# A change to a kernel

A Trainium2 kernel in raw Bass. Each change is traced through the code before it is run; then its result is given, and at the end why.

## The inputs

From the reference program:

~~~python
kernel_name = 'mk_conv_attn_hybrid_d2_conv_nhwc256_r4_748602'
~~~

The reference program's inputs, by name, type and shape:

~~~text
x: float32 [8, 16, 16, 64]
L0_conv_om_kernel: float32 [3, 3, 64, 27]
L0_conv_om_bias: float32 [27]
L0_conv_kernel: float32 [576, 64]
L0_conv_bias: float32 [1, 1, 1, 64]
L1_attn_ln_gamma: float32 [64]
L1_attn_ln_beta: float32 [64]
L1_attn_f_in_proj_w: float32 [256, 64]
L1_attn_f_conv_w: float32 [128, 1, 4]
L1_attn_f_conv_b: float32 [128]
L1_attn_f_x_proj_w: float32 [48, 128]
L1_attn_f_dt_proj_w: float32 [128, 16]
L1_attn_f_dt_proj_b: float32 [128]
L1_attn_f_A_log: float32 [128, 16]
L1_attn_f_D: float32 [128]
L1_attn_f_out_proj_w: float32 [64, 128]
L1_attn_b_in_proj_w: float32 [256, 64]
L1_attn_b_conv_w: float32 [128, 1, 4]
L1_attn_b_conv_b: float32 [128]
L1_attn_b_x_proj_w: float32 [48, 128]
L1_attn_b_dt_proj_w: float32 [128, 16]
L1_attn_b_dt_proj_b: float32 [128]
L1_attn_b_A_log: float32 [128, 16]
L1_attn_b_D: float32 [128]
L1_attn_b_out_proj_w: float32 [64, 128]
L1_ffn_W_gat: float32 [64, 16]
L1_ffn_att_src: float32 [4, 4]
L1_ffn_att_dst: float32 [4, 4]
L1_ffn_b_gat: float32 [16]
L1_ffn_ln_gamma: float32 [16]
L1_ffn_ln_beta: float32 [16]
L1_ffn_W1: float32 [4, 64, 128]
L1_ffn_b1: float32 [4, 128]
L1_ffn_W2: float32 [4, 128, 64]
L1_ffn_b2: float32 [4, 64]
L1_ffn_edge_index: int32 [2, 262144]
~~~

## The kernel

This version passes the check below. Parts that the changes do not touch are left out, as marked.

~~~python
from contextlib import ExitStack
import concourse.bass as bass
from concourse import mybir
P = 128
BATCH, HEIGHT, WIDTH, C = 8, 16, 16, 64
SEQ = HEIGHT * WIDTH
T = BATCH * SEQ
NT = T // P
K2 = 9
OM = 3 * K2
DI, DS, DTR, TAPS = 128, 16, 16, 4
SEQP = SEQ + 2 * (TAPS - 1)
HALF = T // 2
EDGES = 262144
EPP = EDGES // P
LAST = T - 1
HI, LO = 32, 64
HCH = 296
CHUNKS = [(e, min(HCH, EPP - e)) for e in range(0, EPP, HCH)]
CAP = 56
W = 56
ROUNDS = CAP // 8
OMQ = 4
TPQ = NT // OMQ
POOL_TAPS = 5
NPO = T // P
W_AT = (0, 10, 26, 44, W)
WCH = len(W_AT) - 1
WC_MAX = max(b - a for a, b in zip(W_AT, W_AT[1:]))
DVE_NODES = 11
HEADS, EXP = 4, 4
HE = HEADS * EXP
ROW = HE + HEADS
HID = 2 * C
LW = 32
BIG = 1.0e30
LEFT_COLUMN = 8 + (P // LW) * 33
LEFT_ROUND = 4 + 8 * LEFT_COLUMN
# ... lines 39 to 41 left out
ALU = mybir.AluOpType
ACT = mybir.ActivationFunctionType
AX = mybir.AxisListType.X
class Link:
    def __init__(self, eng, sem):
        self.eng, self.sem, self.n = eng, sem, 0
    def __call__(self, ins):
        self.go(ins)
        self.wait()
    def go(self, ins):
        self.n += 1
        ins.then_inc(self.sem, 1)
    def wait(self):
        self.eng.wait_ge(self.sem, self.n)
def program(nc, a, out):
    with ExitStack() as ctx:
        def sb(name, shape, dt=F32):
            return ctx.enter_context(nc.sbuf_tensor(name, shape, dt))
        def sem(name):
            return ctx.enter_context(nc.semaphore(name))
        ps = ctx.enter_context(nc.psum_tensor("ps", [P, 8, 512], F32))
        def banks(lo, n, parts=P):
            return ps[0:parts, lo:lo + n, :].rearrange("p b n -> p (b n)")
        class Arena:
            def __init__(self, name, words):
                self.mem, self.words, self.top = sb(name, [P, words]), words, 0
            def __call__(self, n, dt=F32, parts=P):
                lo, words = self.top, n if dt != BF16 else (n + 1) // 2
                self.top += words
                assert self.top <= self.words, self.top
                v = self.mem[0:parts, lo:lo + words]
                return v if dt == F32 else v.bitcast(dt)
        ident = sb("ident", [P, P])
        ones_f = sb("ones_f", [1, P])
        iota_pi = sb("iota_pi", [P, 1], I32)
        pi_tmp = sb("pi_tmp", [P, 2], I32)
        ph = sb("ph", [P, 1])
        pl = sb("pl", [P, 1])
        pf = sb("pf", [P, 1])
        iota_y = sb("iota_y", [P, 2, K2 * HEIGHT])
        iota_x = sb("iota_x", [P, K2, WIDTH])
        pairmat = sb("pairmat", [P, P])
        iota_n = sb("iota_n", [P, P], BF16)
# ... lines 85 to 90 left out
        b_om = sb("b_om", [OM, 1])
        w_cv = sb("w_cv", [C, K2, C])
        b_cv = sb("b_cv", [1, C])
        in_w = [sb(f"in_w{d}", [P, 2 * DI]) for d in range(2)]
        w_tap = [sb(f"w_tap{d}", [P, TAPS // 2, DI]) for d in range(2)]
# ... lines 96 to 118 left out
        om = sb("om", [P, NT, OM])
        msk = sb("msk", [P, NT, K2])
        lns = sb("lns", [P, 6, NT])
        keys = sb("keys", [P, EPP + CAP])
# ... lines 123 to 168 left out
        one_lo = ar(LO * HCH, BF16).rearrange("p (v e) -> p v e", v=LO)
        s_buf = [ar(K2 * SEQ).rearrange("p (k y x) -> p k y x", k=K2, x=WIDTH)]
        s_t = [ar(2 * K2 * P).rearrange("p (n q) -> p n q", n=2 * K2) for _ in range(2)]
        xk = [ar(2 * K2 * C).rearrange("p (t n) -> p t n", t=2) for _ in range(2)]
        wy = ar(NT * K2 * HEIGHT).rearrange("p (t k y) -> p t k y", t=NT, k=K2)
        ar.top = 0
        src_i = ar(EPP, I32)
# ... lines 176 to 180 left out
        x_dup = ar(NT * 2 * C).rearrange("p (t r c) -> p t r c", t=NT, r=2)
        om_t = s_t[1].rearrange("p n q -> p (n q)")[0:OM, 0:T]
        ar.top = 0
        xnt = ar(BATCH * SEQP).rearrange("p (b s) -> p b s", b=BATCH)
# ... lines 185 to 219 left out
        def chunk_products(wc):
            return prod[:, 0:HE * NPO * wc].rearrange("p (h x j w) -> p h x j w", h=HEADS, x=EXP, j=NPO)
        def chunk_weights(wc):
            return e_c[:, 0:HEADS * NPO * wc].rearrange("p (h j w) -> p h j w", h=HEADS, j=NPO)
# ... lines 224 to 233 left out
        xc = br(T, parts=C).rearrange("p (b q) -> p b q", b=BATCH)
        wx = br(NT * K2 * WIDTH).rearrange("p (t k x) -> p t k x", t=NT, k=K2)
        xn2 = wx.rearrange("p t k x -> p (t k x)")[:, 0:NT * 2 * C].rearrange("p (t r c) -> p t r c", t=NT, r=2)
        s2_at = br.top
        s_buf.append(br(K2 * SEQ).rearrange("p (k y x) -> p k y x", k=K2, x=WIDTH))
        s_rows = [b.rearrange("p k y x -> p k (y x)") for b in s_buf]
        br.top = s2_at
        own1 = br(CAP * P, BF16).rearrange("p (c q) -> p c q", c=CAP)
# ... lines 242 to 250 left out
        res_d = nc.dram_tensor("res_scratch", [T, C], F32).ap()
        tab_d = nc.dram_tensor("node_rows", [T, ROW], F32).ap()
        cnt_d = nc.dram_tensor("hist_scratch", [4, T], F32).ap()
        left_d = nc.dram_tensor("left_scratch", [1, P * (ROW + 1)], F32).ap()
        names = """x_in edge_in wconv_in gb_in wmamba_in cw_in wffn_in att_in pool_step xdup_in ident_ready const_ready dve_step act_step
            xt_ready stats_ready pair_ready var_ready std_ready gn_ready xhat_ready xhat2_ready xc_ready
            omt_psum omt_ready om_ready om_read off_ready abs_step wx_ready
            hat_ready s_ready s2_ready st_psum st_ready xk_psum xk_ready conv_out t1_ready
            onehot_ready onehot_used hist_ready hist_out hist_back
            ln_var ln_std res_ready res_out res_back xn_ready xn2_ready xnt_psum xnt_ready taps_ready
# ... lines 261 to 269 left out
        PRE = ("f_", "b_")
        edge_v = a["edges"].rearrange("r (p e) -> r p e", p=P)
        @block.sync
        def _(sp):
# ... lines 274 to 281 left out
            sp.dma_start(w_cv[:], a["kernel"].rearrange("(k c) n -> c k n", c=C)).then_inc(s["wconv_in"], 16)
            sp.dma_start(b_cv[:], a["bias"]).then_inc(s["wconv_in"], 16)
            sp.dma_start(src_i, edge_v[0]).then_inc(s["edge_in"], 16)
            sp.dma_start(dst_i, edge_v[1]).then_inc(s["edge_in"], 16)
# ... lines 286 to 329 left out
        def _(g):
            k = Link(g, s["pool_step"])
            k(g.memset(ident[:], 0.0))
            k(g.affine_select(out=ident[:], in_=ident[:], compare_op=ALU.not_equal, fill=1.0, base=0,
                              pattern=[[-1, P]], channel_multiplier=1))
            g.sem_inc(s["ident_ready"], 1)
            k(g.memset(ones_f[:], 1.0))
            k(g.memset(ones_b[:], 1.0))
            k(g.memset(pairmat[:], 0.5))
# ... lines 339 to 345 left out
            for i2 in range(2):
                k(g.iota(iota_y[:, i2, :], pattern=[[1, 3], [0, 3], [-1, HEIGHT]], base=8 * i2 - 1, channel_multiplier=0,
                         allow_small_or_imprecise_dtypes=True))
            k(g.iota(iota_x[:], pattern=[[0, 3], [1, 3], [-1, WIDTH]], base=-1, channel_multiplier=0,
                     allow_small_or_imprecise_dtypes=True))
            k(g.iota(iota_n[:], pattern=[[1, P]], base=0, channel_multiplier=0, allow_small_or_imprecise_dtypes=True))
            k(g.iota(iota_j[:], pattern=[[1, NPO]], base=0, channel_multiplier=0, allow_small_or_imprecise_dtypes=True))
            k(g.memset(tri[:], 1.0))
            k(g.affine_select(out=tri[:], in_=tri[:], compare_op=ALU.is_gt, fill=0.0, base=0,
                              pattern=[[1, P]], channel_multiplier=-1))
            k(g.memset(sel[:], 0.0))
            for part in range(3):
                k(g.affine_select(out=sel[:], in_=sel[:], compare_op=ALU.not_equal, fill=1.0, base=-32 * part,
                                  pattern=[[-1, 32]], channel_multiplier=1))
            k(g.memset(tiebreak[:], 1.0))
            g.affine_select(out=tiebreak[:], in_=tiebreak[:], compare_op=ALU.is_gt, fill=0.0, base=0,
                            pattern=[[1, EXP], [-1, EXP]], channel_multiplier=0).then_inc(s["const_ready"], 1)
            for i in range(NT):
                if i % TPQ == 0:
                    g.wait_ge(s["wx_ready"], i // TPQ + 1)
                if i >= 2:
                    g.wait_ge(s["st_psum"], 3 * i - 3)
                kk = slice(K2 - POOL_TAPS, K2)
                g.tensor_tensor(s_buf[i % 2][:, kk], wy[:, i, kk].unsqueeze(3).to_broadcast([P, POOL_TAPS, HEIGHT, WIDTH]),
                                wx[:, i, kk].unsqueeze(2).to_broadcast([P, POOL_TAPS, HEIGHT, WIDTH]), ALU.mult).then_inc(s["s2_ready"], 1)
# ... lines 371 to 407 left out
                        g.tensor_tensor(pause[:, 0:1], pause[:, 2:3], pause[:, 2:3], ALU.add).then_inc(s["pause_step"], 1)
                        g.dma_start(left_all.rearrange("p e r -> p (e r)"), left_d.to_broadcast([P, P * (ROW + 1)])).then_inc(s["left_in"], 16)
                        g.wait_ge(s["left_in"], n * 16 + 16)
            g.wait_ge(s["gate_ready"], 1)
            g.wait_ge(s["eo_read"], 4)
            jj = slice(DVE_NODES, NPO)
            ev = eo[:, jj].rearrange("p j e c -> p (j e) c")
            k(g.tensor_tensor(ev, ev, gate[:, jj].rearrange("p j e -> p (j e)").unsqueeze(2).to_broadcast([P, (NPO - DVE_NODES) * EXP, C]), ALU.mult))
            k(g.tensor_tensor(eo[:, jj, 0:2, :], eo[:, jj, 0:2, :], eo[:, jj, 2:4, :], ALU.add))
            k(g.tensor_tensor(t2[:, jj], t2[:, jj], eo[:, jj, 0, :], ALU.add))
            g.tensor_tensor(t2[:, jj], t2[:, jj], eo[:, jj, 1, :], ALU.add).then_inc(s["out2_ready"], 1)
        @block.tensor
        def _(pe):
            pe.wait_ge(s["ident_ready"], 1)
            pe.wait_ge(s["xdup_in"], 32)
            for i in range(NT):
                m = pe.transpose(ps[:, i // 4, (i % 4) * P:(i % 4) * P + P], x_dup[:, i].rearrange("p r c -> p (r c)"), ident[:])
                if i % 4 == 3:
                    m.then_inc(s["xt_ready"], 1)
            pe.wait_ge(s["const_ready"], 1)
            pe.wait_ge(s["stats_ready"], 1)
            pe.matmul(ps[:, 4, 0:2 * BATCH], pairmat[:], ms[:].rearrange("p b s -> p (b s)"), start=True, stop=True).then_inc(s["pair_ready"], 1)
            pe.wait_ge(s["wconv_in"], 96)
            def om_chunk(q):
                pe.wait_ge(s["xhat_ready"], 2 * q + 2)
                pe.wait_ge(s["xhat2_ready"], 2 * q + 2)
                if q >= 2:
                    pe.wait_ge(s["omt_ready"], q - 1)
                o = ps[0:OM, (4, 7)[q % 2], :]
                for ky in range(3):
                    pe.matmul(o, w_om2[:, ky, :], xpad[:, 2 * q:2 * q + 2, ky:ky + HEIGHT, 0:WIDTH], start=(ky == 0), stop=False)
                for ky in range(3):
                    m = pe.matmul(o, w_om1[:, ky, :], xpad[0:C, 2 * q:2 * q + 2, ky:ky + HEIGHT, 2:2 + WIDTH], start=False, stop=(ky == 2))
                m.then_inc(s["omt_psum"], 1)
            def om_turn(q):
                pe.wait_ge(s["omt_ready"], q + 1)
                if q >= 2:
                    pe.wait_ge(s["om_read"], q - 1)
                for i in range(TPQ):
                    m = pe.transpose(ps[:, 5 + q % 2, OM * i:OM * i + OM], om_t[:, P * (TPQ * q + i):P * (TPQ * q + i) + P], ident[0:OM, 0:OM])
                m.then_inc(s["om_ready"], 1)
            def xk_part(n):
                b, tau, hf = n // 4, (n // 2) % 2, n % 2
                if n >= 1:
                    pe.wait_ge(s["xk_ready"], n)
                pe.matmul(ps[:, 7, 0:288], xc[:, b, P * tau:P * tau + P],
                          w_cv[:].rearrange("p k n -> p (k n)")[:, 288 * hf:288 * hf + 288], start=True, stop=True).then_inc(s["xk_psum"], 1)
            def conv_tail(i):
                b = i // 2
                pe.wait_ge(s["st_ready"], 3 * i + 3)
                pe.wait_ge(s["xk_ready"], 4 * b + 4)
                if i >= 2:
                    pe.wait_ge(s["t1_ready"], i - 1)
                else:
                    pe.wait_ge(s["om_read"], OMQ)
                o = ps[:, 5 + i % 2, 0:C]
                pe.matmul(o, ones_f[:], b_cv[:], start=True, stop=False)
                for t in range(K2):
                    for tau in range(2):
                        m = pe.matmul(o, s_t[i % 2][:, 2 * t + tau, :], xk[b % 2][:, tau, C * t:C * t + C],
                                      start=False, stop=(t == K2 - 1 and tau == 1))
                m.then_inc(s["conv_out"], 1)
            def hist_chunk(ch):
                pe.wait_ge(s["onehot_ready"], ch + 1)
                for e in range(0, CHUNKS[ch][1], 4):
                    for q in range(4):
                        m = pe.matmul(ps[32 * q:32 * q + 32, 4, 0:LO], one_hi[:, :, e + q], one_lo[:, :, e + q],
                                      start=(ch == 0 and e == 0), stop=(ch == len(CHUNKS) - 1 and e == CHUNKS[ch][1] - 4),
                                      tile_position=(0, 32 * q))
                m.then_inc(s["onehot_used"], 1)
            om_chunk(0)
            om_chunk(1)
            om_turn(0)
            om_chunk(2)
            om_turn(1)
            om_chunk(3)
            om_turn(2)
            om_turn(3)
            pe.wait_ge(s["xc_ready"], 1)
            for n in range(4):
                xk_part(n)
            for i in range(NT):
                pe.wait_ge(s["s_ready"], i + 1)
                pe.wait_ge(s["s2_ready"], i + 1)
                for q in range(3):
                    n = 3 * i + q
                    if n >= 2:
                        pe.wait_ge(s["st_ready"], n - 1)
                    for v in range(6):
                        t = 6 * q + v
                        m = pe.transpose(ps[:, 2 * (n % 2) + v // 4, (v % 4) * P:(v % 4) * P + P],
                                         s_rows[i % 2][:, t // 2, (t % 2) * P:(t % 2) * P + P], ident[:])
                    m.then_inc(s["st_psum"], 1)
                if i < NT - 2:
                    xk_part(4 + 2 * i)
                if i:
                    conv_tail(i - 1)
                if i < NT - 2:
                    xk_part(5 + 2 * i)
                if i % 2 == 0 and 1 <= i // 2 < len(CHUNKS):
                    hist_chunk(i // 2 - 1)
            conv_tail(NT - 1)
            pe.wait_ge(s["own_ready"], 1)
            pe.wait_ge(s["t1_ready"], NT - 1)
            for c in range(CAP):
                m = pe.matmul(ps[:, 5, 0:P], tri[:], own1[:, c, :], start=(c == 0), stop=(c == CAP - 1))
            m.then_inc(s["base_psum"], 1)
            hist_chunk(len(CHUNKS) - 1)
            for i in range(NT):
                if i in (0, NT - TPQ):
                    pe.wait_ge(s["xn2_ready"], 1 + (i > 0))
                m = pe.transpose(ps[:, i // 4, (i % 4) * P:(i % 4) * P + P], xn2[:, i].rearrange("p r c -> p (r c)"), ident[:])
                if i in (NT - TPQ - 1, NT - 1):
                    m.then_inc(s["xnt_psum"], 1)
            pe.wait_ge(s["xnt_ready"], 4)
            pe.wait_ge(s["taps_ready"], 4)
            pe.wait_ge(s["wmamba_in"], 2 * 8 * 16)
            for d in range(2):
                pe.matmul(ps[:, 7, DI * d:DI * d + DI], xd_w[d][:], dp_w[d][:], start=True, stop=True).then_inc(s["dtw_psum"], 1)
            def project_x(d):
                for hf in range(2):
                    if d:
                        pe.wait_ge(s["rest_ready"], hf + 1)
                    for q in (2 * hf, 2 * hf + 1):
                        for j in range(TAPS // 2):
                            shift = 2 * j if d == 0 else TAPS + 1 - 2 * j
                            m = pe.matmul(ps[:, q, :], w_tap[d][:, j, :], xnt[:, 2 * q:2 * q + 2, shift:shift + SEQ],
                                          start=(j == 0), stop=(j == TAPS // 2 - 1))
                    m.then_inc(s["xs_psum"], 1)
            def project_z(d):
                for hf in range(2):
                    if d:
                        pe.wait_ge(s["sp_abs"], 2 + hf + 1)
                        pe.wait_ge(s["sp_relu"], 2 + hf + 1)
                    for q in (2 * hf, 2 * hf + 1):
                        m = pe.matmul(ps[:, 4 + q, :], in_w[d][0:C, DI:2 * DI], xnt[0:C, 2 * q:2 * q + 2, TAPS - 1:TAPS - 1 + SEQ],
                                      start=True, stop=True)
                    m.then_inc(s["z_psum"], 1)
            def project_bc_dt(d):
                for hf in range(2):
                    pe.wait_ge(s["xs_ready"], 2 * d + hf + 1)
                    for q in (2 * hf, 2 * hf + 1):
                        m = pe.matmul(ps[0:96, q, :], xp_w[d][:], xs[d][:, 512 * q:512 * q + 512], start=True, stop=True)
                    m.then_inc(s["dbc_psum"], 1)
                for hf in range(2):
                    if d == 0:
                        pe.wait_ge(s["z_ready"], hf + 1)
                    else:
                        pe.wait_ge(s["sp_abs"], hf + 1)
                        pe.wait_ge(s["sp_relu"], hf + 1)
                    for q in (2 * hf, 2 * hf + 1):
                        m = pe.matmul(ps[:, 4 + q, :], dt_w[d][:], xs[d][:, 512 * q:512 * q + 512], start=True, stop=True)
                    m.then_inc(s["dt_psum"], 1)
            project_x(0)
# ... lines 562 to 571 left out
            pe.wait_ge(s["left_count"], 1)
            pe.transpose(ps[0:1, 1, 0:P], nleft[:, 0:1], ident[:]).then_inc(s["left_psum"], 1)
            pe.wait_ge(s["idx_ready"], 1)
            pe.wait_ge(s["left_known"], 1)
# ... lines 576 to 578 left out
            def rows(d, hf, i0, n, e):
                pe.wait_ge(s["scan_ready"], n + 1)
                for q in range(2):
                    m = pe.matmul(ps[:, 6 * e + q, :], sel[:, i0].to_broadcast([96, P]),
                                  bc3[d][0:96, hf * HALF + 512 * q:hf * HALF + 512 * q + 512], start=True, stop=True)
                m.then_inc(s["b_psum"], 1)
            def rows_c(d, hf, i0, n):
                pe.wait_ge(s["c_ready"], n + 1)
                for q in range(2):
                    m = pe.matmul(ps[:, 2 + q, :], sel[:, i0].to_broadcast([96, P]),
                                  bc3[d][0:96, hf * HALF + 512 * q:hf * HALF + 512 * q + 512], start=True, stop=True)
                m.then_inc(s["c_psum"], 1)
            def add_state(n, e):
                pe.wait_ge(s["g_ready"], n + 3)
                for q in range(2):
                    m = pe.matmul(ps[:, 4 + q, :], ident[:], gg[e][:, 512 * q:512 * q + 512], start=False, stop=True, skip_group_check=True)
                m.then_inc(s["g_used"], 1)
            def first_rows(blk):
                d, hf = blk // 2, blk % 2
                pe.wait_ge(s["bc_ready"], d + 1)
                for e in range(2):
                    rows(d, hf, slice(e, e + 1), 16 * blk + e, e)
                    rows_c(d, hf, slice(DS + e, DS + e + 1), 16 * blk + e)
# ... lines 602 to 605 left out
            for blk in range(4):
# ... lines 607 to 612 left out
                for q in range(2):
                    c0 = hf * HALF + 512 * q
                    pe.matmul(ps[:, 4 + q, :], diag_d[d][:], xs[d][:, c0:c0 + 512], start=True, stop=True)
                for e in range(2):
                    add_state(16 * blk + e, e)
# ... lines 618 to 633 left out
            for j in range(NPO):
                if j % (NPO // 2) == 0:
                    pe.wait_ge(s["diff_ready"], 1 + j // (NPO // 2))
                m = pe.transpose(ps[0:C, 4 + j // 4, (j % 4) * P:(j % 4) * P + P], d_tok[:, j, :], ident[:])
                if j % 4 == 3:
                    m.then_inc(s["dt2_psum"], 1)
            pe.wait_ge(s["wffn_in"], 80)
            for j in range(NPO):
                if j % 4 == 0:
                    pe.wait_ge(s["dt2_ready"], j // 4 + 1)
                m = pe.matmul(ps[:, 2, HE * j:HE * j + HE], diff_t[:, P * j:P * j + P], w_gat[:], start=True, stop=True)
            m.then_inc(s["h_psum"], 1)
            pe.wait_ge(s["v_ready"], 1)
            for j in range(NPO):
                m = pe.transpose(ps[0:C, 4 + j // 4, (j % 4) * P:(j % 4) * P + P], v_tok[:, j, :], ident[:])
                if j % 4 == 3:
                    m.then_inc(s["vt_psum"], 1)
            def expert_out(n):
                q, e = n // EXP, n % EXP
                if e == 0:
                    if q >= 2:
                        pe.wait_ge(s["eo_read"], q - 1)
                    for bank in range(2):
                        for part in range(3):
                            pe.matmul(ps[:, 4 * (q % 2) + bank, :], ones_b[:], b2_part[:, part:part + 1, :].to_broadcast([1, 2, EXP * C]),
                                      start=(part == 0), stop=(part == 2))
                pe.wait_ge(s["hid_ready"], n + 1)
                for jj in range(4):
                    o = 256 * (jj % 2) + C * e
                    m = pe.matmul(ps[:, 4 * (q % 2) + jj // 2, o:o + C], hid[n % 2][:, P * jj:P * jj + P], w2[:, e, :],
                                  start=False, stop=True, skip_group_check=True)
                m.then_inc(s["eo_psum"], 1)
            pe.wait_ge(s["b2_ready"], 1)
            for n in range(4 * EXP):
                q, e = n // EXP, n % EXP
                if n >= 2:
                    pe.wait_ge(s["hid_ready"], n - 1)
                else:
                    pe.wait_ge(s["vt_ready"], 4)
                pe.matmul(ps[:, 6 + n % 2, :], w1[:, e, :], vt[:, 512 * q:512 * q + 512], start=True, stop=True).then_inc(s["hid_psum"], 1)
                if n:
                    expert_out(n - 1)
            expert_out(4 * EXP - 1)
        @block.scalar
        def _(act):
            f = act.activation
            k = Link(act, s["act_step"])
            act.wait_ge(s["var_ready"], 1)
            f(gnv[:, 1, :], gnv[:, 0, :], ACT.Sqrt).then_inc(s["std_ready"], 1)
            act.wait_ge(s["const_ready"], 1)
            act.wait_ge(s["gn_ready"], 1)
            for b in range(BATCH):
                f(xpad[C:P, b, 1:1 + HEIGHT, 0:WIDTH], ps[C:P, b // 2, (b % 2) * SEQ:(b % 2) * SEQ + SEQ].rearrange("p (y x) -> p y x", x=WIDTH),
                  ACT.Identity, scale=gnv[C:P, 1, b:b + 1], bias=gnv[C:P, 2, b:b + 1]).then_inc(s["xhat2_ready"], 1)
            act.wait_ge(s["xhat_ready"], BATCH)
            f(xc.rearrange("p b (y x) -> p b y x", x=WIDTH), xpad[0:C, :, 1:1 + HEIGHT, 1:1 + WIDTH], ACT.Copy).then_inc(s["xc_ready"], 1)
            def om_copy(q):
                act.wait_ge(s["omt_psum"], q + 1)
                f(om_t[:, 512 * q:512 * q + 512], ps[0:OM, (4, 7)[q % 2], :], ACT.Identity, bias=b_om[:]).then_inc(s["omt_ready"], 1)
            def hats(q):
                ii = slice(TPQ * q, TPQ * q + TPQ)
                act.wait_ge(s["off_ready"], q + 1)
                f(wx[:, ii], wx[:, ii], ACT.Abs, bias=pl[:]).then_inc(s["abs_step"], 1)
                f(wy[:, ii], wy[:, ii], ACT.Abs, bias=ph[:]).then_inc(s["abs_step"], 1)
                act.wait_ge(s["abs_step"], 2 * q + 1)
                f(wx[:, ii], wx[:, ii], ACT.Relu, scale=-1.0, bias=1.0)
                act.wait_ge(s["abs_step"], 2 * q + 2)
                f(wy[:, ii], wy[:, ii], ACT.Relu, scale=-1.0, bias=1.0)
                f(msk[:, ii], om[:, ii, 2 * K2:OM], ACT.Sigmoid).then_inc(s["hat_ready"], 1)
            om_copy(0)
            om_copy(1)
            hats(0)
            om_copy(2)
            om_copy(3)
            def xk_copy(n):
                b, tau, hf = n // 4, (n // 2) % 2, n % 2
                act.wait_ge(s["xk_psum"], n + 1)
                if b >= 2:
                    act.wait_ge(s["conv_out"], 2 * b - 2)
                f(xk[b % 2][:, tau, 288 * hf:288 * hf + 288], ps[:, 7, 0:288], ACT.Copy).then_inc(s["xk_ready"], 1)
            def ln_root(n):
                sl = slice(TPQ * (n // 2), TPQ * (n // 2) + TPQ)
                act.wait_ge(s["ln_var"], n + 1)
                f(lns[:, 4, sl], lns[:, 3, sl], ACT.Sqrt).then_inc(s["ln_std"], 1)
            for n in range(4):
                xk_copy(n)
            for i in range(NT):
                if i >= 2:
                    act.wait_ge(s["conv_out"], i - 1)
                for q in range(3):
                    n = 3 * i + q
                    act.wait_ge(s["st_psum"], n + 1)
                    f(s_t[i % 2][:, 6 * q:6 * q + 6, :].rearrange("p n q -> p (n q)"), banks(2 * (n % 2), 2)[:, 0:6 * P], ACT.Copy).then_inc(s["st_ready"], 1)
                if i < NT - 2:
                    xk_copy(4 + 2 * i)
                    xk_copy(5 + 2 * i)
                if 1 <= i < OMQ:
                    hats(i)
                if i >= 6 and i % TPQ in (2, 3):
                    ln_root(2 * (i // TPQ - 1) + i % 2)
            ln_root(6)
            act.wait_ge(s["s_ready"], NT)
            act.wait_ge(s["s2_ready"], NT)
            for part in range(2):
                sl = slice(0, NT - TPQ) if part == 0 else slice(NT - TPQ, NT)
                act.wait_ge(s["xn_ready"], 3 + part)
                f(xn2[:, sl, 0, :], x_tok[:, sl], ACT.Copy)
                f(xn2[:, sl, 1, :], x_tok[:, sl], ACT.Copy).then_inc(s["xn2_ready"], 1)
                if part == 0:
                    ln_root(7)
            act.wait_ge(s["gb_in"], 32)
            act.wait_ge(s["da_zero"], 1)
            for part in range(2):
                act.wait_ge(s["xnt_psum"], part + 1)
                bb = slice(0, 6) if part == 0 else slice(6, 8)
                for r in range(2):
                    rr = slice(C * r, C * r + C)
                    f(xnt[rr, bb, TAPS - 1 - r:TAPS - 1 - r + SEQ], ps[rr, 3 * part:3 + part, :].rearrange("p b n -> p (b n)").rearrange("p (b s) -> p b s", s=SEQ),
                      ACT.Identity, scale=gb[rr, 0:1], bias=gb[rr, 1:2]).then_inc(s["xnt_ready"], 1)
            act.wait_ge(s["wmamba_in"], 2 * 8 * 16)
            for d in range(2):
                f(neg_a[d][:], neg_a[d][:], ACT.Exp).then_inc(s["nega_ready"], 1)
            for d in range(2):
                act.wait_ge(s["dtw_psum"], 2)
                f(dt_w[d][:], ps[:, 7, DI * d:DI * d + DI], ACT.Copy).then_inc(s["dtw_ready"], 1)
            cols = [slice(HALF * hf, HALF * hf + HALF) for hf in range(2)]
            def silu_z(d):
                for hf in range(2):
                    act.wait_ge(s["z_psum"], 2 * d + hf + 1)
                    f(zs[d][:, cols[hf]], banks(4 + 2 * hf, 2), ACT.Silu).then_inc(s["z_ready"], 1)
            for d in range(2):
                for hf in range(2):
                    act.wait_ge(s["xs_psum"], 2 * d + hf + 1)
                    f(xs[d][:, cols[hf]], banks(2 * hf, 2), ACT.Silu, bias=vec[d][:, 0:1]).then_inc(s["xs_ready"], 1)
                if d == 0:
                    silu_z(d)
                for hf in range(2):
                    act.wait_ge(s["dbc_psum"], 2 * d + hf + 1)
                    f(bc3[d][0:96, cols[hf]], banks(2 * hf, 2, 96), ACT.Copy).then_inc(s["hi_ready"], 1)
                if d:
                    act.wait_ge(s["dt_ready"], d)
                for hf in range(2):
                    act.wait_ge(s["dt_psum"], 2 * d + hf + 1)
# ... lines 777 to 786 left out
            for d in range(2):
# ... lines 788 to 790 left out
                for hf in range(2):
                    blk, c0 = 2 * d + hf, hf * HALF
                    src = dtv[d][:, c0:c0 + HALF].rearrange("p (b s) -> p b s", s=SEQ)[:, :, lo:lo + SEQ - 1]
                    with act.Fori(0, DS // 2) as it:
                        for e in range(2):
# ... lines 796 to 801 left out
                            f(cs[e], banks(2, 2), ACT.Copy).then_inc(s["c_ready"], 1)
            f(pause[:, 3:4], ident[:, 0:1], ACT.Sqrt)
            for q in range(4):
                act.wait_ge(s["dt2_psum"], q + 1)
# ... lines 806 to 814 left out
            def hidden(n):
                q, e = n // EXP, n % EXP
                act.wait_ge(s["hid_psum"], n + 1)
                if n >= 2:
                    act.wait_ge(s["eo_psum"], n - 1)
                f(hid[n % 2], ps[:, 6 + n % 2, :], ACT.Gelu, bias=b1[:, e:e + 1]).then_inc(s["hid_ready"], 1)
                if e == 0 and q:
                    act.wait_ge(s["eo_psum"], 4 * q)
                    f(eo[:, 4 * q - 4:4 * q].rearrange("p j e c -> p (j e c)"), banks(4 * ((q - 1) % 2), 2), ACT.Copy).then_inc(s["eo_read"], 1)
# ... lines 824 to 850 left out
        def _(v):
            k = Link(v, s["dve_step"])
            def bc(ap, axis, n):
                shape = list(ap.unsqueeze(axis).shape)
                shape[axis] = n
                return ap.unsqueeze(axis).to_broadcast(shape)
# ... lines 857 to 891 left out
            for d in range(2):
                for r in range(2):
                    rr, tap = slice(C * r, C * r + C), (r if d == 0 else 1 - r)
                    tt(w_tap[d][rr], bc(in_w[d][rr, 0:DI], 1, TAPS // 2), cw_b[d][rr, tap:TAPS:2, :], ALU.mult).then_inc(s["taps_ready"], 1)
            v.wait_ge(s["wmamba_in"], 2 * 8 * 16)
            for d in range(2):
                ts(diag_d[d][:], ident[:], vec[d][:, 2:3], None, ALU.mult).then_inc(s["diag_ready"], 1)
            v.wait_ge(s["edge_in"], 32)
            k.go(v.tensor_copy(e_tmp, src_i))
# ... lines 901 to 903 left out
            def read_om(q):
                v.wait_ge(s["om_ready"], q + 1)
                v.tensor_copy(om[:, TPQ * q:TPQ * q + TPQ].rearrange("p t n -> p (t n)"), ps[:, 5 + q % 2, 0:TPQ * OM]).then_inc(s["om_read"], 1)
            def offsets(q):
                ii = slice(TPQ * q, TPQ * q + TPQ)
                for i2 in range(2):
                    jj = slice(TPQ * q + i2, TPQ * q + TPQ, 2)
                    k.go(tt(wy[:, jj], bc(om[:, jj, 0:2 * K2:2], 3, HEIGHT),
                            bc(iota_y[:, i2, :].rearrange("p (k y) -> p k y", k=K2), 1, TPQ // 2), ALU.add))
                tt(wx[:, ii], bc(om[:, ii, 1:2 * K2:2], 3, WIDTH), bc(iota_x[:], 1, TPQ), ALU.add).then_inc(s["off_ready"], 1)
            def masks(q):
                ii = slice(TPQ * q, TPQ * q + TPQ)
                v.wait_ge(s["hat_ready"], q + 1)
                k(ts(msk[:, ii], msk[:, ii], 2.0, None, ALU.mult))
                tt(wx[:, ii], wx[:, ii], bc(msk[:, ii], 3, WIDTH), ALU.mult).then_inc(s["wx_ready"], 1)
            read_om(0)
            v.wait_ge(s["om_read"], 1)
            offsets(0)
            k(ts(e_tmp, e_tmp, float(LAST), None, ALU.is_lt))
# ... lines 923 to 928 left out
            def conv_sum(i):
                v.wait_ge(s["conv_out"], i + 1)
                tt(x_tok[:, i, :], x_tok[:, i, :], ps[:, 5 + i % 2, 0:C], ALU.add).then_inc(s["t1_ready"], 1)
            def norm(dst, src, diff, sq, st, n, width, out_sem):
                k(v.tensor_reduce(out=st[:, 0, :], in_=src, axis=AX, op=ALU.add))
# ... lines 934 to 941 left out
                if out_sem is None:
                    k(m)
                else:
                    m.then_inc(out_sem, 1)
            def center(sl, src):
                k(v.tensor_reduce(out=lns[:, 0, sl], in_=src, axis=AX, op=ALU.add))
                k(ts(lns[:, 1, sl], lns[:, 0, sl], 1.0 / C, None, ALU.mult))
                k(tt(lnd, src, bc(lns[:, 1, sl], 2, C), ALU.subtract))
                k(tt(lsq, lnd, lnd, ALU.mult))
                k(v.tensor_reduce(out=lns[:, 2, sl], in_=lsq, axis=AX, op=ALU.add))
                ts(lns[:, 3, sl], lns[:, 2, sl], 1.0 / C, 1e-5, ALU.mult, ALU.add).then_inc(s["ln_var"], 1)
            def ln_first(g):
                sl = slice(TPQ * g, TPQ * g + TPQ)
                center(sl, x_tok[:, sl])
            def ln_second(g):
                sl = slice(TPQ * g, TPQ * g + TPQ)
                v.wait_ge(s["ln_std"], 2 * g + 1)
                k(v.reciprocal(lns[:, 5, sl], lns[:, 4, sl]))
                k(tt(un, lnd, bc(lns[:, 5, sl], 2, C), ALU.mult))
                tt(x_tok[:, sl], x_tok[:, sl], un, ALU.add).then_inc(s["res_ready"], 1)
                center(sl, un)
            def ln_end(g):
                sl = slice(TPQ * g, TPQ * g + TPQ)
                v.wait_ge(s["ln_std"], 2 * g + 2)
                k(v.reciprocal(lns[:, 5, sl], lns[:, 4, sl]))
                v.wait_ge(s["res_out"], 16 * g + 16)
                tt(x_tok[:, sl], lnd, bc(lns[:, 5, sl], 2, C), ALU.mult).then_inc(s["xn_ready"], 1)
            def onehots(ch, part):
                e0, en = CHUNKS[ch]
                if ch and part == 0:
                    v.wait_ge(s["onehot_used"], ch)
                for x in range(part * (HI + LO) // 2, (part + 1) * (HI + LO) // 2):
                    if x < HI:
                        m = ts(one_hi[:, x, 0:en], hi_b[:, e0:e0 + en], float(x), None, ALU.is_equal)
                    else:
                        m = ts(one_lo[:, x - HI, 0:en], lo_b[:, e0:e0 + en], float(x - HI), None, ALU.is_equal)
                    if x < HI + LO - 1:
                        k.go(m)
                    else:
                        m.then_inc(s["onehot_ready"], 1)
            def extract(r):
                k(v.max(out=comp[:, 8 * r:8 * r + 8], in_=keys[:, 0:EPP]))
                k.go(v.match_replace(out=keys[:, 0:EPP], in_to_replace=comp[:, 8 * r:8 * r + 8], in_values=keys[:, 0:EPP], imm_value=0.0))
            for i in range(NT):
                if i % TPQ == 0:
                    masks(i // TPQ)
                    v.wait_ge(s["wx_ready"], i // TPQ + 1)
                if i >= 2:
                    v.wait_ge(s["st_psum"], 3 * i - 3)
                kk = slice(0, K2 - POOL_TAPS)
                tt(s_buf[i % 2][:, kk], bc(wy[:, i, kk], 3, WIDTH), bc(wx[:, i, kk], 2, HEIGHT), ALU.mult).then_inc(s["s_ready"], 1)
                if i == 0:
                    v.wait_ge(s["x_in"], 16)
                    read_om(2)
                    read_om(3)
                    v.wait_ge(s["om_read"], OMQ)
                if 1 <= i < OMQ:
                    offsets(i)
                if i >= 3:
                    conv_sum(i - 3)
                g = i // TPQ - 1
                if g >= 0 and i % TPQ == 2:
                    v.wait_ge(s["t1_ready"], TPQ * g + TPQ)
                    ln_first(g)
                elif g >= 0 and i % TPQ == 3:
                    ln_second(g)
                elif g >= 1 and i % TPQ == 0:
                    ln_end(g - 1)
                if i % 2 and 1 <= i // 2 <= ROUNDS:
                    k.wait()
                    extract(i // 2 - 1)
                if 1 <= i <= 2 * len(CHUNKS):
                    onehots((i - 1) // 2, (i - 1) % 2)
            k.wait()
            k(ts(key_i[:], comp, -1.0, None, ALU.add))
            k(ts(int_a[:, 0, :], key_i[:], 15, None, ALU.arith_shift_right))
            k(v.tensor_copy(owner[:], int_a[:, 0, :]))
            k(v.tensor_copy(owner_b[:], owner[:]))
            k(ts(int_a[:, 0, :], key_i[:], 4, 127, ALU.arith_shift_right, ALU.bitwise_and))
            k(ts(dig[:, 0, :], int_a[:, 0, :], 1.0, None, ALU.add))
            k(ts(int_a[:, 1, :], key_i[:], 11, 15, ALU.arith_shift_right, ALU.bitwise_and))
            k(ts(int_a[:, 2, :], key_i[:], 15, None, ALU.bitwise_and))
            k(stt(out=dig[:, 1, :], in0=int_a[:, 2, :], scalar=16.0, in1=int_a[:, 1, :], op0=ALU.mult, op1=ALU.add))
            k(v.memset(same[:, 0:1], 0.0))
            k(tt(same[:, 1:CAP], owner[:, 1:CAP], owner[:, 0:CAP - 1], ALU.is_equal))
            k(v.tensor_tensor_scan(run[:], same[:], same[:], 0.0, ALU.mult, ALU.add))
            conv_sum(NT - 3)
            v.wait_ge(s["st_psum"], 3 * NT)
            tt(own1, bc(iota_n[:], 1, CAP), bc(owner_b[:], 2, P), ALU.is_equal).then_inc(s["own_ready"], 1)
            conv_sum(NT - 2)
            ln_end(2)
            conv_sum(NT - 1)
            v.wait_ge(s["t1_ready"], NT)
            ln_first(3)
            ln_second(3)
            ln_end(3)
            v.wait_ge(s["base_psum"], 1)
            k(ts(base_b[:], ps[:, 5, 0:P], float(P), None, ALU.min))
            v.sem_inc(s["base_read"], 1)
            k(tt(look, own1, bc(base_b[:], 1, CAP), ALU.mult))
            v.wait_ge(s["onehot_used"], len(CHUNKS))
            v.tensor_copy(hist_s[:], ps[:, 4, 0:LO]).then_inc(s["hist_ready"], 1)
            for r in range(2):
                rr = slice(C * r, C * r + C)
                k(v.memset(xnt[rr, :, 0:TAPS - 1 - r], 0.0))
                m = v.memset(xnt[rr, :, TAPS - 1 - r + SEQ:SEQP], 0.0)
                if r:
                    m.then_inc(s["da_zero"], 1)
                else:
                    k(m)
            k(v.tensor_reduce(out=slot[:], in_=look, axis=AX, op=ALU.add))
            k(tt(slot[:], slot[:], run[:], ALU.add))
            k(tt(slot1, bc(iota_n[:, 0:W], 1, CAP), bc(slot[:], 2, W), ALU.is_equal))
            k(tt(pay[:, :, 0, :], slot1, bc(dig[:, 0, :], 2, W), ALU.mult))
            tt(pay[:, :, 1, :], slot1, bc(dig[:, 1, :], 2, W), ALU.mult).then_inc(s["pay_ready"], 1)
            k(stt(out=comp, in0=slot[:], scalar=float(W) - 0.5, in1=comp, op0=ALU.is_gt, op1=ALU.mult))
            ts(key_tmp, keys[:], 0.5, 0.0, ALU.is_gt, ALU.add, accum_out=nleft[:, 0:1]).then_inc(s["left_count"], 1)
            for d in range(2):
                for hf in range(2):
                    cols = slice(HALF * hf, HALF * hf + HALF)
                    v.wait_ge(s["hi_ready"], 2 * d + hf + 1)
# ... lines 1063 to 1096 left out
            def no_decay(d):
                first = 0 if d == 0 else SEQ - 1
                k(v.memset(da[0].rearrange("p (b s) -> p b s", s=SEQ)[:, :, first:first + 1], 0.0))
                v.memset(da[1].rearrange("p (b s) -> p b s", s=SEQ)[:, :, first:first + 1], 0.0).then_inc(s["da_zero"], 1)
            def scan_state(blk, n, e):
                d, c0 = blk // 2, (blk % 2) * HALF
                b = banks(6 * e, 2)
                v.wait_ge(s["b_psum"], n + 1)
                tt(b, uu[d][:, c0:c0 + HALF], b, ALU.mult).then_inc(s["b_made"], 1)
                v.wait_ge(s["da_ready"], n + 1)
                v.wait_ge(s["g_ready"], n + 1)
                v.wait_ge(s["b_made"], n + 1)
                o, x0, x1 = hh[e], da[e], b
                if d:
                    o, x0, x1 = o[:, ::-1], x0[:, ::-1], x1[:, ::-1]
                v.tensor_tensor_scan(o, x0, x1, 0.0, ALU.mult, ALU.add).then_inc(s["scan_ready"], 1)
            def gated(blk):
                d, c0 = blk // 2, (blk % 2) * HALF
                v.wait_ge(s["g_used"], 16 * blk + 18)
                tt(zs[d][:, c0:c0 + HALF], zs[d][:, c0:c0 + HALF], banks(4, 2), ALU.mult).then_inc(s["yg_ready"], 1)
# ... lines 1117 to 1160 left out
            def lrelu(dst, src):
                return stt(out=dst, in0=src, scalar=0.2, in1=src, op0=ALU.mult, op1=ALU.max)
# ... lines 1163 to 1172 left out
            for t in (g1, g2):
                k(lrelu(t[:], t[:]))
                m = tt(t[:], t[:], mcur[:], ALU.subtract)
                if t is g1:
                    k(m)
                else:
                    m.then_inc(s["e_in"], 1)
            v.wait_ge(s["exp_ready"], 2)
# ... lines 1181 to 1186 left out
            def flat(x):
                return x.rearrange("p h j w -> p (h j) w")
# ... lines 1189 to 1214 left out
                def step(ins):
                    done[0] += 1
                    ins.then_inc(s["left_step"], 1)
                    v.wait_ge(s["left_step"], at + done[0])
# ... lines 1219 to 1297 left out
INS = ["x", "om_kernel", "om_bias", "kernel", "bias", "edges", "ln_gb", "w_gat", "att", "rows16", "w1", "b1", "w2", "b2"] + [
    p + n for p in ("f_", "b_") for n in ("in_w", "conv_w", "vec", "xp_w", "xd_w", "dp_w", "a_log", "o_w")]
def laid_out(x, **w):
    import numpy as np
    def c(v):
        return np.ascontiguousarray(v)
    r = {
        "x": c(x).reshape(T, C), "om_kernel": c(w["L0_conv_om_kernel"]).reshape(K2, C, OM),
        "om_bias": c(w["L0_conv_om_bias"]).reshape(OM, 1), "kernel": c(w["L0_conv_kernel"]),
        "bias": c(w["L0_conv_bias"]).reshape(1, C), "edges": c(w["L1_ffn_edge_index"]),
# ... lines 1308 to 1315 left out
        def m(n):
            return np.asarray(w["L1_attn_" + p + n])
# ... lines 1318 to 1326 left out
def kernel(**inputs):
    import numpy as np
    import concourse.bacc as bacc
    from concourse.bass_utils import run_bass_kernel_spmd
    nc = bacc.Bacc("TRN2", target_bir_lowering=False, num_devices=1)
    arrays = laid_out(**{n: np.asarray(v) for n, v in inputs.items()})
    a = {n: nc.dram_tensor("dram_" + n, arrays[n].shape, mybir.dt.from_np(arrays[n].dtype), kind="ExternalInput").ap() for n in INS}
    out = nc.dram_tensor("out", [T, C], F32, kind="ExternalOutput").ap()
    program(nc, a, out)
    r = run_bass_kernel_spmd(nc, [{"dram_" + n: arrays[n] for n in INS}], core_ids=[0])
    return r.results[0]["out"].reshape(BATCH, HEIGHT, WIDTH, C)
~~~

## The check

Each version is built for the chip and then run in the instruction-level simulator with its race detector on. The run must end, and the outputs must be finite and agree with the reference within bounds. A version can fail by a data race, a semaphore race, a deadlock, NaN or inf, wrong values, a read of memory that it has not written, or a refusal by the build. The simulator fills memory that was never written with NaN and refuses most reads of bytes that still belong to an earlier tile.

## Change 1, to the kernel above

~~~diff
--- before.py
+++ after.py
@@ -452,21 +452,31 @@
                     pe.wait_ge(s["xk_ready"], n)
                 pe.matmul(ps[:, 7, 0:288], xc[:, b, P * tau:P * tau + P],
                           w_cv[:].rearrange("p k n -> p (k n)")[:, 288 * hf:288 * hf + 288], start=True, stop=True).then_inc(s["xk_psum"], 1)
-            def conv_tail(i):
+            def conv_part(i, part):
                 b = i // 2
-                pe.wait_ge(s["st_ready"], 3 * i + 3)
-                pe.wait_ge(s["xk_ready"], 4 * b + 4)
-                if i >= 2:
-                    pe.wait_ge(s["t1_ready"], i - 1)
-                else:
-                    pe.wait_ge(s["om_read"], OMQ)
                 o = ps[:, 5 + i % 2, 0:C]
-                pe.matmul(o, ones_f[:], b_cv[:], start=True, stop=False)
-                for t in range(K2):
-                    for tau in range(2):
-                        m = pe.matmul(o, s_t[i % 2][:, 2 * t + tau, :], xk[b % 2][:, tau, C * t:C * t + C],
-                                      start=False, stop=(t == K2 - 1 and tau == 1))
-                m.then_inc(s["conv_out"], 1)
+                if part == 0:
+                    pe.wait_ge(s["st_ready"], 3 * i + 3)
+                    pe.wait_ge(s["xk_ready"], 4 * b + 4)
+                    if i >= 2:
+                        pe.wait_ge(s["t1_ready"], i - 1)
+                    else:
+                        pe.wait_ge(s["om_read"], OMQ)
+                    pe.matmul(o, ones_f[:], b_cv[:], start=True, stop=False)
+                for n in range(K2 * part, K2 * part + K2):
+                    t, tau = n // 2, n % 2
+                    m = pe.matmul(o, s_t[i % 2][:, n, :], xk[b % 2][:, tau, C * t:C * t + C], start=False, stop=(n == 2 * K2 - 1))
+                if part:
+                    m.then_inc(s["conv_out"], 1)
+            def turn_s(i, q):
+                n = 3 * i + q
+                if n >= 2:
+                    pe.wait_ge(s["st_ready"], n - 1)
+                for v in range(6):
+                    t = 6 * q + v
+                    m = pe.transpose(ps[:, 2 * (n % 2) + v // 4, (v % 4) * P:(v % 4) * P + P],
+                                     s_rows[i % 2][:, t // 2, (t % 2) * P:(t % 2) * P + P], ident[:])
+                m.then_inc(s["st_psum"], 1)
             def hist_chunk(ch):
                 pe.wait_ge(s["onehot_ready"], ch + 1)
                 for e in range(0, CHUNKS[ch][1], 4):
@@ -489,24 +499,21 @@
             for i in range(NT):
                 pe.wait_ge(s["s_ready"], i + 1)
                 pe.wait_ge(s["s2_ready"], i + 1)
-                for q in range(3):
-                    n = 3 * i + q
-                    if n >= 2:
-                        pe.wait_ge(s["st_ready"], n - 1)
-                    for v in range(6):
-                        t = 6 * q + v
-                        m = pe.transpose(ps[:, 2 * (n % 2) + v // 4, (v % 4) * P:(v % 4) * P + P],
-                                         s_rows[i % 2][:, t // 2, (t % 2) * P:(t % 2) * P + P], ident[:])
-                    m.then_inc(s["st_psum"], 1)
+                turn_s(i, 0)
+                turn_s(i, 1)
+                if 1 <= i < NT - 1:
+                    xk_part(3 + 2 * i)
+                if i:
+                    conv_part(i - 1, 0)
+                turn_s(i, 2)
+                if i:
+                    conv_part(i - 1, 1)
                 if i < NT - 2:
                     xk_part(4 + 2 * i)
-                if i:
-                    conv_tail(i - 1)
-                if i < NT - 2:
-                    xk_part(5 + 2 * i)
                 if i % 2 == 0 and 1 <= i // 2 < len(CHUNKS):
                     hist_chunk(i // 2 - 1)
-            conv_tail(NT - 1)
+            conv_part(NT - 1, 0)
+            conv_part(NT - 1, 1)
             pe.wait_ge(s["own_ready"], 1)
             pe.wait_ge(s["t1_ready"], NT - 1)
             for c in range(CAP):
@@ -724,9 +731,10 @@
                     n = 3 * i + q
                     act.wait_ge(s["st_psum"], n + 1)
                     f(s_t[i % 2][:, 6 * q:6 * q + 6, :].rearrange("p n q -> p (n q)"), banks(2 * (n % 2), 2)[:, 0:6 * P], ACT.Copy).then_inc(s["st_ready"], 1)
+                    if q == 1 and 1 <= i < NT - 1:
+                        xk_copy(3 + 2 * i)
                 if i < NT - 2:
                     xk_copy(4 + 2 * i)
-                    xk_copy(5 + 2 * i)
                 if 1 <= i < OMQ:
                     hats(i)
                 if i >= 6 and i % TPQ in (2, 3):
@@ -1000,18 +1008,18 @@
                 if i >= 3:
                     conv_sum(i - 3)
                 g = i // TPQ - 1
-                if g >= 0 and i % TPQ == 2:
-                    v.wait_ge(s["t1_ready"], TPQ * g + TPQ)
-                    ln_first(g)
-                elif g >= 0 and i % TPQ == 3:
+                if g >= 0 and i % TPQ == 3:
                     ln_second(g)
-                elif g >= 1 and i % TPQ == 0:
-                    ln_end(g - 1)
                 if i % 2 and 1 <= i // 2 <= ROUNDS:
                     k.wait()
                     extract(i // 2 - 1)
                 if 1 <= i <= 2 * len(CHUNKS):
                     onehots((i - 1) // 2, (i - 1) % 2)
+                if g >= 0 and i % TPQ == 2:
+                    v.wait_ge(s["t1_ready"], TPQ * g + TPQ)
+                    ln_first(g)
+                elif g >= 1 and i % TPQ == 0:
+                    ln_end(g - 1)
             k.wait()
             k(ts(key_i[:], comp, -1.0, None, ALU.add))
             k(ts(int_a[:, 0, :], key_i[:], 15, None, ALU.arith_shift_right))
~~~

### Trace

1. The hunks in order.
 - PE helpers: `conv_tail(i)` becomes `conv_part(i, part)` in two halves of nine matmuls (PSUM bank 5 + i%2, `s_t`, `xk`, `conv_out`). `turn_s(i, q)` is the old transpose body (banks 0-3, `st_psum`).
 - PE loop: turn 0, turn 1, `xk_part(3 + 2 * i)`, first conv half, turn 2, second conv half, `xk_part(4 + 2 * i)`, histogram. After the loop come both halves of tile 15.
 - ACT loop: `xk_copy(3 + 2 * i)` follows the q == 1 copy, and `xk_copy(5 + 2 * i)` goes.
 - DVE loop: `ln_first` and `ln_end` move behind `extract` and `onehots`; `ln_second` stays.

2. Are the indices of the conv halves right? Part 0 covers n = 0..8 and part 1 covers n = 9..17. With `t, tau = n // 2, n % 2`, n = 9 gives t = 4, tau = 1, and `s_t[i % 2][:, n, :]` equals the old `2 * t + tau`. The stop flag falls at n = 17. All 18 products and the bias are issued once, in the old order, and `conv_out` rises once per tile on the last matmul.

3. Does anything break the accumulation group left open between the halves? For i = 5, tile 4 opens bank 5. Between its halves only `turn_s(5, 2)` runs: n = 17, banks 2 and 3. The Trainium skill's PSUM page limits a `first_mm` clear to the bank of the output, and says a 2-byte transpose clears its bank in the same way; both stay outside bank 5. `xk_part` writes bank 7 and comes before part 0 or after part 1. `hist_chunk` writes bank 4, after part 1. Bank 5 or 6 keeps its bits.

4. Is the xk order the same on both queues? PE: 0..3 before the loop; i = 0: 4; i = 1: 5, 6; i = 2: 7, 8; i = 7: 17, 18; i = 13: 29, 30; i = 14: 31 (14 < 15 holds); i = 15: none. ACT: i = 0: 4; i = 1: 5 after q1, 6 at the end; i = 13: 29, 30; i = 14: 31. Both run 0..31 without gap, so `wait_ge(s["xk_psum"], n + 1)` names the right product.

5. Bank 7 reuse: `xk_part(n)` waits `xk_ready` >= n. For i = 7, n = 17 needs 17, which `xk_copy(16)` gives at the end of ACT trip 6. n = 18 needs `xk_copy(17)`, which stands after the q1 copy of trip 7; that copy needs `st_psum` >= 23, from `turn_s(7, 1)`, issued before `xk_part(17)`. PE does not overwrite an unread bank.

6. Is `xk` full before conv reads it? Tile 2b is first read at trip 2b + 1 with `xk_ready` >= 4b + 4. Its last part, n = 4b + 3 = 3 + 2(2b), is issued at trip 2b, a trip earlier. Tile 2: needs 8, n = 7 at trip 2. Tile 14: needs 32, n = 31 at trip 14. Tiles 0 and 1 need 4, given before the loop. The wait in part 0 also covers part 1, which follows on the same queue.

7. Can a copy overwrite `xk` while conv reads it? n = 8 (b = 2, slot 0) waits `conv_out` >= 2, meaning tiles 0 and 1 are complete. Tile 1 ends in `conv_part(1, 1)` at PE trip 2, before `xk_part(8)`. n = 12 (slot 1) waits for 4: tile 3 ends at trip 4 before `xk_part(12)`. n = 11 at trip 4 writes slot 0 while tile 3 reads slot 1. n = 31 waits 12, met at PE trip 12. No overlap, and no wait needs a later PE instruction.

8. `s_t` reuse: ACT trip i waits `conv_out` >= i - 1 before writing `s_t[i % 2]`, so tile i - 2 is complete. That increment now comes from `conv_part(i - 2, 1)` at PE trip i - 1. Trip 2 waits 1, from PE trip 1. Tile i - 1's halves in trip i read the other slot. The longer span of reading is still fenced, because the increment is on part 1.

9. Turn banks: n = 3i + 2 waits `st_ready` >= 3i + 1, the q0 copy of the same ACT trip. Within its ACT trip that copy depends only on turn 0 and `conv_out` >= i - 1. n = 3i + 1 waits 3i, the last copy of the previous trip. The alternation is as before. On ACT, the inserted xk_copy stands between q1 and q2; it needs `xk_part(3 + 2 * i)`, which PE issues before conv part 0 and turn 2. No cycle.

10. Part 0 now stands before turn 2, so its wait `t1_ready` >= i - 2 could form a new cycle. That count is `conv_sum(i - 3)` in DVE trip i. Before it, DVE trip i waits `st_psum` >= 3i - 3, which is PE trip i - 2, and wx and hat values: `masks(1)` at i = 4 needs `hats(1)`, ACT trip 1. `conv_sum(i - 3)` needs `conv_out` >= i - 2, from PE trip i - 2. None waits on turn 2 of PE trip i. At i = 1 the wait is `om_read` >= 4, from `read_om(3)` in DVE trip 0; at i = 2 it is the same already-met count. Pool waits only on `st_psum` >= 3i - 3 too.

11. DVE reorder, progress. At i = 6: `conv_sum(3)`, `onehots(2, 1)` (part 1 has no wait), then `ln_first(0)` with `t1_ready` >= 4, met by the sum just issued. ACT `ln_root(0)` at the end of trip 6 waits `ln_var` >= 1; DVE reaches it without ACT trip 7. At i = 7, `ln_second(0)` waits `ln_std` >= 1, then `onehots(3, 0)` waits `onehot_used` >= 3, from `hist_chunk(2)` at PE trip 6. That in turn needs `onehot_ready` 3, given at DVE trip 6 now before `ln_first`. At i = 8: `onehots(3, 1)`, then `ln_end(0)`; `ln_std` >= 2 comes from ACT trip 7 and `res_out` >= 16 from the store of residuals, whose issuing lines are left out; its trigger `res_ready` was raised in trip 7. Trip 14: `onehots(6, 1)`, `ln_first(2)`; trip 15 `ln_second(2)`. No cycle.

12. DVE reorder, data. The Vector page warns that DRAIN does not make same-engine read-after-write safe, so each pair needs a wait. `center` uses `k(...)` up to `lns[:, 2]`; `lns[:, 3]` goes to ACT through `ln_var` and returns through `ln_std`. `lnd` is k-waited before `ln_second` reads it. `extract` starts with `k.wait()`, and extract runs on odd trips while the moved calls run on even ones, so those two never swap. Pending `k.go` one-hots write `one_hi` and `one_lo`, which `center` and `ln_end` do not name, and the first `k(...)` waits for all of them. `ln_end` reads `lnd` in trip 8, and the next writer is `ln_first(1)` in trip 10, after the k waits of trip 9. `conv_sum` to `center` is closed by the retained `t1_ready` wait.

13. After the loop: `conv_part(15, 0)` waits `st_ready` >= 48, `xk_ready` >= 32 and `t1_ready` >= 14. `conv_sum(13)` is issued by DVE after the loop and needs only `conv_out` >= 14. The DVE wait `st_psum` >= 48 is met by PE trip 15, whose part 0 needs `t1_ready` >= 13, from `conv_sum(12)` in DVE trip 15. The base matmuls on bank 5 still wait `t1_ready` >= 15, so tile 14 is read out first.

14. The riskiest new access is the conv group held open in bank 5 or 6 across turn 2, together with the earlier `t1_ready` wait. The bank numbers `2 * (n % 2) + v // 4` close the first, and `conv_sum(i - 3)` ahead of every later DVE wait closes the second. No fault was found. The forecast is a pass, with a small remainder for left-out lines.

Verdict before the run: it passes the check (chance of passing: 93 in 100).

### Result

The version passed the check. It also gave the right result on a Trainium2 chip.

## Why change 1 passed

A near version deadlocked:

~~~text
DeadlockException: Deadlock detected!
simulate(): machine quiescent with 53 timeline(s) still parked — deadlock:
  core 0 I-180: parked on SemWait { wait: SyncWait { sync_type: semaphore, id: 129, ant_name: Some("wx_ready"), wait_mode: sem_ge_imm, wait_value: Some(2), wait_reg: None }, receive_overhead_ns: 8 }
  core 0 I-4357: parked on SemWait { wait: SyncWait { sync_type: semaphore, id: 137, ant_name: Some("conv_out"), wait_mode: sem_ge_imm, wait_value: Some(2), wait_reg: None }, receive_overhead_ns: 8 }
[cut]
~~~

From that version to this one:

~~~diff
--- before.py
+++ after.py
@@ -502,13 +502,13 @@
                 turn_s(i, 0)
                 turn_s(i, 1)
-                if i < NT - 2:
-                    xk_part(4 + 2 * i)
+                if 1 <= i < NT - 1:
+                    xk_part(3 + 2 * i)
                 if i:
                     conv_part(i - 1, 0)
                 turn_s(i, 2)
-                if i < NT - 2:
-                    xk_part(5 + 2 * i)
                 if i:
                     conv_part(i - 1, 1)
+                if i < NT - 2:
+                    xk_part(4 + 2 * i)
                 if i % 2 == 0 and 1 <= i // 2 < len(CHUNKS):
                     hist_chunk(i // 2 - 1)
@@ -732,7 +732,8 @@
                     act.wait_ge(s["st_psum"], n + 1)
                     f(s_t[i % 2][:, 6 * q:6 * q + 6, :].rearrange("p n q -> p (n q)"), banks(2 * (n % 2), 2)[:, 0:6 * P], ACT.Copy).then_inc(s["st_ready"], 1)
+                    if q == 1 and 1 <= i < NT - 1:
+                        xk_copy(3 + 2 * i)
                 if i < NT - 2:
                     xk_copy(4 + 2 * i)
-                    xk_copy(5 + 2 * i)
                 if 1 <= i < OMQ:
                     hats(i)
@@ -1008,11 +1009,6 @@
                     conv_sum(i - 3)
                 g = i // TPQ - 1
-                if g >= 0 and i % TPQ == 2:
-                    v.wait_ge(s["t1_ready"], TPQ * g + TPQ)
-                    ln_first(g)
-                elif g >= 0 and i % TPQ == 3:
+                if g >= 0 and i % TPQ == 3:
                     ln_second(g)
-                elif g >= 1 and i % TPQ == 0:
-                    ln_end(g - 1)
                 if i % 2 and 1 <= i // 2 <= ROUNDS:
                     k.wait()
@@ -1020,4 +1016,9 @@
                 if 1 <= i <= 2 * len(CHUNKS):
                     onehots((i - 1) // 2, (i - 1) % 2)
+                if g >= 0 and i % TPQ == 2:
+                    v.wait_ge(s["t1_ready"], TPQ * g + TPQ)
+                    ln_first(g)
+                elif g >= 1 and i % TPQ == 0:
+                    ln_end(g - 1)
             k.wait()
             k(ts(key_i[:], comp, -1.0, None, ALU.add))
~~~

The tightest place is the loop between the `xk` products and the conv halves. `xk_copy(8)` is the first copy with b = 2 and waits `conv_out` >= 2, the end of tile 1. That increment comes from `conv_part(1, 1)` in PE trip 2. `xk_part(n)` waits `xk_ready` >= n, so `xk_part(9)` cannot pass before `xk_copy(8)`.

In this version `conv_part(i - 1, 1)` stands before `xk_part(4 + 2 * i)`, and n = 9 moves to trip 3 through `xk_part(3 + 2 * i)`. The only product before the halves in trip 2 is n = 7, and `xk_copy(7)` has no `conv_out` wait.

The near version issued `xk_part(8)` before the halves and `xk_part(9)` before `conv_part(i - 1, 1)`. PE then waited for `xk_copy(8)`, and ACT for tile 1. I-4357, parked on `conv_out` >= 2, is likely that copy's wait. `hist_chunk(0)` also stood behind the blocked PE, so by the code DVE stops in trip 3 at `onehot_used` >= 1. `masks(1)` never runs, and Pool in trip 4 parks on `wx_ready` >= 2, likely I-180. The rule, that a queue cannot pass its own unmet wait, comes from the code and fits the message.

The trace in hindsight. The forecast was right. Step 7 decided it: n = 8 waits `conv_out` >= 2, and tile 1 ends "before `xk_part(8)`"; step 4 gives n = 9 to trip 3.

Step 10 is false in "Pool waits only on `st_psum` >= 3i - 3 too". Pool also has `g.wait_ge(s["wx_ready"], i // TPQ + 1)` at every fourth trip, 2 at i = 4, the value parked on in the near run. Here DVE trip 3 needs `onehot_used` >= 1 from `hist_chunk(0)` in PE trip 2, so `masks(1)` runs.

Step 14 ranks the open bank and `t1_ready` highest; the near run failed in the loop that step 7 closed.

Step 11 rested on the left-out store behind `res_out`; the pass shows that wait is met.

To carry over. When an accumulation is split and other products are placed between its halves, check for each such product whether its slot-release wait needs a copy that itself waits for the second half's increment, starting at the first trip where that copy's wait applies.
